# A change to a kernel

A Trainium2 kernel in Tile. Each change is traced through the code before it is run; then its result is given, and at the end why.

## The inputs

From the reference program:

~~~python
kernel_name = 'mk_macaron_d2_jaxref_r4_a1a2ec'
~~~

The reference program's inputs, by name, type and shape:

~~~text
L0_attn_x: float32 [8, 512, 256]
L0_attn_Wv: float32 [256, 256]
L0_attn_Wk: float32 [256, 256]
L0_attn_bk: float32 [256]
L0_attn_Wq: float32 [256, 256]
L0_attn_bq: float32 [256]
L0_attn_Wo: float32 [256, 256]
L0_ffn_w_gate: float32 [704, 256]
L0_ffn_w_up: float32 [704, 256]
L0_ffn_w_down: float32 [256, 704]
L1_attn_wq: float32 [256, 256]
L1_attn_aq: float32 [16, 256]
L1_attn_bq: float32 [256, 16]
L1_attn_wk: float32 [256, 256]
L1_attn_ak: float32 [16, 256]
L1_attn_bk: float32 [256, 16]
L1_attn_wv: float32 [256, 256]
L1_attn_av: float32 [16, 256]
L1_attn_bv: float32 [256, 16]
L1_attn_wo: float32 [256, 256]
L1_attn_ao: float32 [16, 256]
L1_attn_bo: float32 [256, 16]
L1_ffn_gamma_x: float32 [256]
L1_ffn_gamma_slot: float32 [256]
L1_ffn_slot_embeds: float32 [8, 128, 256]
L1_ffn_w1: float32 [256, 1024]
L1_ffn_w2: float32 [1024, 256]
~~~

## The kernel

This version passes the check below.

~~~python
from contextlib import ExitStack
import numpy as np
import concourse.bacc as bacc
import concourse.bass as bass
import concourse.tile as tile
from concourse import mybir
from concourse._compat import with_exitstack
from concourse.bass_utils import run_bass_kernel_spmd
from concourse.masks import make_causal_mask, make_identity
FP = mybir.dt.float32
I32 = mybir.dt.int32
AF = mybir.ActivationFunctionType
ALU = mybir.AluOpType
AX = mybir.AxisListType
PSUM = bass.MemoryType.PSUM
P = 128
D = 256
KD = D // P
S = 512
NT = S // P
FF = 704
FH = FF // 2
NFC = (FF + P - 1) // P
HEADS = 16
HD = D // HEADS
HPT = P // HD
RANK = 16
SLOTS = 1024
NS = SLOTS // P
HID = 1024
NH = HID // P
DECAY = 0.99
LN_EPS = 1e-5
NORM_EPS = 1e-12
QBLK = 16
SHRINK = 1.0 - 2.0**-22
ROUND = 1.5 * 2.0**22
EXPONENT = 0x7F800000
STAGES = ("ffn", "retention", "ffn", "moe", "attention", "moe")
@with_exitstack
def macaron(ctx: ExitStack, tc: tile.TileContext, a: dict, out: bass.AP):
    nc = tc.nc
    B = out.shape[0]
    const = ctx.enter_context(tc.tile_pool(name="const", bufs=1))
    xres = ctx.enter_context(tc.tile_pool(name="xres", bufs=1))
    small = ctx.enter_context(tc.tile_pool(name="small", bufs=4))
    psum = ctx.enter_context(tc.tile_pool(name="psum", bufs=1, space=PSUM))
    def bank(name):
        return psum.tile([P, 512], FP, tag="one", name=name, bufs=4)
    def banks(name):
        return psum.tile([P, 2, 512], FP, tag="two", name=name, bufs=2)
    xs = []
    for b in range(B):
        xb = xres.tile([P, NT, D], FP, tag=f"x{b}", name=f"x{b}")
        xs.append(xb)
    def load_x(b):
        nc.sync.dma_start(out=xs[b], in_=a["L0_attn_x"][b].rearrange("(c p) d -> p c d", p=P))
    def weight(name, shape, src):
        t = const.tile(shape, FP, tag=name, name=name)
        nc.sync.dma_start(out=t, in_=src)
        return t
    def rows(src):
        return src.rearrange("(c p) d -> p c d", p=P)
    ident = const.tile([P, P], FP, tag="ident", name="ident")
    make_identity(nc, ident)
    causal = const.tile([P, P], FP, tag="causal", name="causal")
    make_causal_mask(nc, causal, mask_val=-1e30)
    neghalf = const.tile([P, NS], FP, tag="neghalf", name="neghalf")
    nc.gpsimd.memset(neghalf, -0.5)
    load_x(0)
    def power(src, n, name):
        r = small.tile([P, NS], FP, tag="power", name=name)
        nc.gpsimd.tensor_tensor(out=r[:, :n], in0=src, in1=neghalf[:, :n], op=ALU.pow)
        return r[:, :n]
    def moments(b, name):
        st = small.tile([P, NT, 6], FP, tag="st", name=f"st_{name}")
        mv = small.tile([P, NT, 2], FP, tag="mv", name=f"mv_{name}")
        for c in range(NT):
            nc.vector.bn_stats(out=st[:, c, :], in_=xs[b][:, c, :])
            nc.vector.bn_aggr(out=mv[:, c, :], in_=st[:, c, :])
        ve = small.tile([P, NT], FP, tag="ve", name=f"ve_{name}")
        nc.vector.tensor_scalar(ve, mv[:, :, 1], LN_EPS, None, ALU.add)
        return mv, power(ve, NT, f"rstd_{name}")
    def centred(dst, b, mv, scale):
        for c in range(NT):
            nc.vector.tensor_scalar(
                dst[:, c, :], xs[b][:, c, :], mv[:, c, 0:1], scale[:, c : c + 1], ALU.subtract, ALU.mult
            )
    def tokens_to_columns(dst, src, name, scale=None, copy=None):
        for d in range(KD):
            ps = bank(f"tr_{name}_{d}")
            for c in range(NT):
                nc.tensor.transpose(ps[:, c * P : (c + 1) * P], src[:, c, d * P : (d + 1) * P], ident)
            if scale is None:
                nc.scalar.copy(dst[:, d, :], ps)
            else:
                nc.vector.tensor_scalar(dst[:, d, :], ps, scale[:, d : d + 1], None, ALU.mult)
    def layernorm_columns(pool, b, name):
        mv, rstd = moments(b, name)
        y = pool.tile([P, NT, D], FP, tag="y", name=f"y_{name}")
        centred(y, b, mv, rstd)
        yT = pool.tile([P, KD, S], FP, tag="yT", name=f"yT_{name}")
        tokens_to_columns(yT, y, name)
        return yT
    def quantise(pool, v, name):
        w = v.shape[1]
        n = w // QBLK
        v3 = v.rearrange("p (n k) -> p n k", k=QBLK)
        amax = pool.tile([P, n], FP, tag=f"amax{n}", name=f"amax_{name}")
        nc.vector.tensor_reduce(amax, v3, AX.X, ALU.max, apply_absolute_value=True)
        scale = pool.tile([P, n], FP, tag=f"scale{n}", name=f"scale_{name}")
        nc.vector.tensor_scalar(scale, amax, 1.0 / 6.0, 1e-12, ALU.mult, ALU.max)
        rec = pool.tile([P, n], FP, tag=f"rec{n}", name=f"rec_{name}")
        nc.vector.reciprocal(rec, scale)
        nc.vector.tensor_scalar(rec, rec, SHRINK, None, ALU.mult)
        nc.vector.tensor_tensor(v3, v3, rec.unsqueeze(2).to_broadcast([P, n, QBLK]), ALU.mult)
        e = pool.tile([P, w], FP, tag=f"e{n}", name=f"e_{name}")
        nc.vector.tensor_scalar(e.bitcast(I32), v.bitcast(I32), EXPONENT, None, ALU.bitwise_and)
        nc.vector.tensor_scalar(e, e, 1.0, None, ALU.max)
        nc.vector.scalar_tensor_tensor(v, e, ROUND, v, ALU.mult, ALU.add)
        nc.vector.scalar_tensor_tensor(v, e, -ROUND, v, ALU.mult, ALU.add)
        nc.vector.tensor_tensor(v3, v3, scale.unsqueeze(2).to_broadcast([P, n, QBLK]), ALU.mult)
    w_in = const.tile([P, KD, 2 * FF], FP, tag="w_in", name="w_in")
    w_dn = const.tile([P, NFC, D], FP, tag="w_dn", name="w_dn")
    seT = const.tile([P, KD, SLOTS], FP, tag="seT", name="seT")
    lora = {}
    with tc.tile_pool(name="prep", bufs=1) as prep:
        nw = 2 * FF // P
        full, rest = FF // P, FF % P
        gu = prep.tile([P, nw, D], FP, tag="gu", name="gu")
        wg, wu = a["L0_ffn_w_gate"], a["L0_ffn_w_up"]
        nc.sync.dma_start(out=gu[:, :full, :], in_=rows(wg[: full * P]))
        nc.sync.dma_start(out=gu[:rest, full, :], in_=wg[full * P :])
        nc.sync.dma_start(out=gu[rest:, full, :], in_=wu[: P - rest])
        nc.sync.dma_start(out=gu[:, full + 1 :, :], in_=rows(wu[P - rest :]))
        dn = prep.tile([P, KD, FF], FP, tag="dn", name="dn")
        nc.sync.dma_start(out=dn, in_=rows(a["L0_ffn_w_down"]))
        for b in range(1, B):
            load_x(b)
        Wq = weight("Wq", [P, KD, D], rows(a["L0_attn_Wq"]))
        Wk = weight("Wk", [P, KD, D], rows(a["L0_attn_Wk"]))
        Wv = weight("Wv", [P, KD, D], rows(a["L0_attn_Wv"]))
        Wo = weight("Wo", [P, KD, D], rows(a["L0_attn_Wo"]))
        bq = weight("bq", [P, KD], a["L0_attn_bq"].rearrange("(c p) -> p c", p=P))
        bk = weight("bk", [P, KD], a["L0_attn_bk"].rearrange("(c p) -> p c", p=P))
        decT = weight("decT", [P, P], a["decay_T"])
        dec0 = weight("dec0", [P, P], a["decay_first"])
        decl = weight("decl", [P, 1], a["decay_last"])
        hmask = weight("hmask", [P, HPT], a["head_mask"])
        gx = weight("gx", [P, KD], a["L1_ffn_gamma_x"].rearrange("(c p) -> p c", p=P))
        gs = weight("gs", [P, KD], a["L1_ffn_gamma_slot"].rearrange("(c p) -> p c", p=P))
        w1 = weight("w1", [P, KD, HID], rows(a["L1_ffn_w1"]))
        w2 = weight("w2", [P, NH, D], rows(a["L1_ffn_w2"]))
        se = prep.tile([P, NS, D], FP, tag="se", name="se")
        nc.sync.dma_start(out=se, in_=a["L1_ffn_slot_embeds"].rearrange("c p d -> p c d"))
        quantise(prep, gu.rearrange("p c d -> p (c d)"), "gu")
        for c in range(nw):
            ps = bank(f"gut_{c}")
            for d in range(KD):
                nc.tensor.transpose(ps[:, d * P : (d + 1) * P], gu[:, c, d * P : (d + 1) * P], ident)
            nc.scalar.copy(
                w_in[:, :, c * P : (c + 1) * P], ps[:, : KD * P].rearrange("p (d n) -> p d n", d=KD)
            )
        quantise(prep, dn.rearrange("p c d -> p (c d)"), "dn")
        for c in range(NFC):
            k = min(P, FF - c * P)
            ps = bank(f"dnt_{c}")
            for d in range(KD):
                nc.tensor.transpose(ps[:k, d * P : (d + 1) * P], dn[:, d, c * P : c * P + k], ident)
            nc.scalar.copy(w_dn[:k, c, :], ps[:k, :D])
        for n in "qkvo":
            wT = prep.tile([P, KD, D], FP, tag="wT", name=f"wT_{n}", bufs=2)
            nc.sync.dma_start(out=wT, in_=rows(a[f"L1_attn_w{n}"]))
            la = prep.tile([RANK, D], FP, tag="la", name=f"la_{n}", bufs=2)
            nc.sync.dma_start(out=la, in_=a[f"L1_attn_a{n}"])
            lb = prep.tile([RANK, D], FP, tag="lb", name=f"lb_{n}", bufs=2)
            nc.sync.dma_start(out=lb, in_=a[f"L1_attn_b{n}"])
            eff = const.tile([P, KD, D], FP, tag=f"eff{n}", name=f"eff{n}")
            ps = bank(f"lora_{n}")
            for d in range(KD):
                nc.tensor.matmul(
                    ps[:, d * D : (d + 1) * D], la[:, d * P : (d + 1) * P], lb, start=True, stop=True
                )
            nc.vector.scalar_tensor_tensor(
                eff, ps.rearrange("p (c d) -> p c d", c=KD), 1.0 / RANK, wT, ALU.mult, ALU.add
            )
            lora[n] = eff
        ss = prep.tile([P, NS], FP, tag="ss", name="ss")
        sq = prep.tile([P, D], FP, tag="sq", name="sq")
        for c in range(NS):
            nc.scalar.activation(sq, se[:, c, :], AF.Square, accum_out=ss[:, c : c + 1])
        nc.vector.tensor_scalar(ss, ss, NORM_EPS**2, None, ALU.max)
        rn = power(ss, NS, "rn_se")
        for c in range(NS):
            nc.vector.tensor_scalar(
                se[:, c, :], se[:, c, :], rn[:, c : c + 1], float(D) ** 0.5, ALU.mult, ALU.mult
            )
        for h in range(NS // NT):
            tokens_to_columns(
                seT[:, :, h * S : (h + 1) * S], se[:, h * NT : (h + 1) * NT, :], f"se{h}", scale=gs
            )
    def ffn(tag):
        with tc.tile_pool(name=f"ffn{tag}", bufs=2) as pool:
            for b in range(B):
                nm = f"f{tag}_{b}"
                mv, rstd = moments(b, nm)
                y = pool.tile([P, NT, D], FP, tag="y", name=f"y_{nm}")
                centred(y, b, mv, rstd)
                quantise(pool, y.rearrange("p c d -> p (c d)"), f"x_{nm}")
                yT = pool.tile([P, KD, S], FP, tag="yT", name=f"yT_{nm}")
                tokens_to_columns(yT, y, nm)
                for g in range(NT // 2):
                    h = pool.tile([P, 2, FF], FP, tag="h", name=f"h_{nm}_{g}")
                    for c in range(2):
                        t = 2 * g + c
                        for f in range(2):
                            gate = bank(f"gate_{nm}_{t}_{f}")
                            up = bank(f"up_{nm}_{t}_{f}")
                            for ps, off in ((gate, 0), (up, FF)):
                                for d in range(KD):
                                    nc.tensor.matmul(
                                        ps[:, :FH],
                                        yT[:, d, t * P : (t + 1) * P],
                                        w_in[:, d, off + f * FH : off + (f + 1) * FH],
                                        start=(d == 0),
                                        stop=(d == KD - 1),
                                    )
                            sil = pool.tile([P, FH], FP, tag="sil", name=f"sil_{nm}_{t}_{f}")
                            nc.scalar.activation(sil, gate[:, :FH], AF.Silu)
                            nc.vector.tensor_tensor(h[:, c, f * FH : (f + 1) * FH], sil, up[:, :FH], ALU.mult)
                    quantise(pool, h.rearrange("p c f -> p (c f)"), f"h_{nm}_{g}")
                    hT = pool.tile([P, NFC, 2 * P], FP, tag="hT", name=f"hT_{nm}_{g}")
                    for f in range(NFC):
                        k = min(P, FF - f * P)
                        ps = bank(f"hTp_{nm}_{g}_{f}")
                        for c in range(2):
                            nc.tensor.transpose(ps[:k, c * P : (c + 1) * P], h[:, c, f * P : f * P + k], ident)
                        nc.scalar.copy(hT[:k, f, :], ps[:k, : 2 * P])
                    ps = bank(f"dn_{nm}_{g}")
                    for c in range(2):
                        for f in range(NFC):
                            k = min(P, FF - f * P)
                            nc.tensor.matmul(
                                ps[:, c * D : (c + 1) * D],
                                hT[:k, f, c * P : (c + 1) * P],
                                w_dn[:k, f, :],
                                start=(f == 0),
                                stop=(f == NFC - 1),
                            )
                    xv = xs[b][:, 2 * g : 2 * g + 2, :]
                    nc.vector.scalar_tensor_tensor(
                        xv, ps.rearrange("p (c d) -> p c d", c=2), 0.5, xv, ALU.mult, ALU.add
                    )
    def project(dst_bank, yT, w, o):
        for d in range(KD):
            nc.tensor.matmul(
                dst_bank, w[:, d, o * P : (o + 1) * P], yT[:, d, :], start=(d == 0), stop=(d == KD - 1)
            )
    def project_tokens(dst, yT, w, t):
        for d in range(KD):
            nc.tensor.matmul(
                dst, yT[:, d, t * P : (t + 1) * P], w[:, d, :], start=(d == 0), stop=(d == KD - 1)
            )
    def retention(tag):
        block_decay = DECAY**P
        with tc.tile_pool(name=f"ret{tag}", bufs=2) as pool:
            for b in range(B):
                nm = f"r{tag}_{b}"
                yT = layernorm_columns(pool, b, nm)
                qT = pool.tile([P, KD, S], FP, tag="qT", name=f"qT_{nm}")
                kT = pool.tile([P, KD, S], FP, tag="kT", name=f"kT_{nm}")
                for o in range(KD):
                    for dst, w, bias in ((qT, Wq, bq), (kT, Wk, bk)):
                        ps = bank(f"qk_{nm}_{o}")
                        project(ps, yT, w, o)
                        nc.scalar.activation(dst[:, o, :], ps, AF.Sigmoid, bias=bias[:, o : o + 1])
                v = pool.tile([P, NT, D], FP, tag="v", name=f"v_{nm}")
                vd = pool.tile([P, NT - 1, D], FP, tag="vd", name=f"vd_{nm}")
                for g in range(NT // 2):
                    ps = bank(f"v_{nm}_{g}")
                    for c in range(2):
                        project_tokens(ps[:, c * D : (c + 1) * D], yT, Wv, 2 * g + c)
                    nc.scalar.activation(
                        v[:, 2 * g : 2 * g + 2, :], ps.rearrange("p (c d) -> p c d", c=2), AF.Copy, scale=1.0 - DECAY
                    )
                nc.vector.tensor_scalar(vd, v[:, : NT - 1, :], decl, None, ALU.mult)
                qd = pool.tile([P, KD, NT - 1, P], FP, tag="qd", name=f"qd_{nm}")
                for o in range(KD):
                    nc.vector.tensor_tensor(
                        qd[:, o],
                        qT[:, o, P:].rearrange("p (n t) -> p n t", t=P),
                        dec0.unsqueeze(1).to_broadcast([P, NT - 1, P]),
                        ALU.mult,
                    )
                k = pool.tile([P, NT - 1, D], FP, tag="k", name=f"k_{nm}")
                for n in range(NT - 1):
                    ps = bank(f"k_{nm}_{n}")
                    for o in range(KD):
                        nc.tensor.transpose(ps[:, o * P : (o + 1) * P], kT[:, o, n * P : (n + 1) * P], ident)
                    nc.scalar.copy(k[:, n, :], ps[:, :D])
                ps = bank(f"a_{nm}")
                for n in range(NT):
                    sl = slice(n * P, (n + 1) * P)
                    for o in range(KD):
                        nc.tensor.matmul(ps[:, sl], kT[:, o, sl], qT[:, o, sl], start=(o == 0), stop=(o == KD - 1))
                aT = pool.tile([P, NT, P], FP, tag="aT", name=f"aT_{nm}")
                nc.vector.tensor_tensor(
                    aT,
                    ps.rearrange("p (n t) -> p n t", t=P),
                    decT.unsqueeze(1).to_broadcast([P, NT, P]),
                    ALU.mult,
                )
                kv = pool.tile([P, NT - 1, KD, D], FP, tag="kv", name=f"kv_{nm}")
                for n in range(NT - 1):
                    ps = bank(f"kv_{nm}_{n}")
                    for o in range(KD):
                        nc.tensor.matmul(
                            ps[:, o * D : (o + 1) * D], k[:, n, o * P : (o + 1) * P], vd[:, n, :], start=True, stop=True
                        )
                    ps3 = ps.rearrange("p (o d) -> p o d", o=KD)
                    if n == 0:
                        nc.vector.tensor_copy(kv[:, n], ps3)
                    else:
                        nc.vector.scalar_tensor_tensor(kv[:, n], kv[:, n - 1], block_decay, ps3, ALU.mult, ALU.add)
                ytT = pool.tile([P, KD, S], FP, tag="ytT", name=f"ytT_{nm}")
                for o in range(KD):
                    vs = slice(o * P, (o + 1) * P)
                    ps = bank(f"yt_{nm}_{o}")
                    for n in range(NT):
                        sl = slice(n * P, (n + 1) * P)
                        nc.tensor.matmul(ps[:, sl], v[:, n, vs], aT[:, n, :], start=True, stop=(n == 0))
                        if n > 0:
                            for d in range(KD):
                                nc.tensor.matmul(
                                    ps[:, sl], kv[:, n - 1, d, vs], qd[:, d, n - 1, :], start=False, stop=(d == KD - 1)
                                )
                    nc.scalar.copy(ytT[:, o, :], ps)
                for g in range(NT // 2):
                    ps = bank(f"o_{nm}_{g}")
                    for c in range(2):
                        project_tokens(ps[:, c * D : (c + 1) * D], ytT, Wo, 2 * g + c)
                    xv = xs[b][:, 2 * g : 2 * g + 2, :]
                    nc.vector.tensor_tensor(xv, xv, ps.rearrange("p (c d) -> p c d", c=2), ALU.add)
    def moe(tag):
        nh = SLOTS // S
        with tc.tile_pool(name=f"moe{tag}", bufs=2) as pool:
            for b in range(B):
                nm = f"m{tag}_{b}"
                mv, rstd = moments(b, nm)
                nsq = small.tile([P, NT], FP, tag="nsq", name=f"nsq_{nm}")
                nc.vector.tensor_tensor(nsq, rstd, rstd, ALU.mult)
                nc.vector.tensor_tensor(nsq, nsq, mv[:, :, 1], ALU.mult)
                nc.vector.tensor_scalar(nsq, nsq, float(D), NORM_EPS**2, ALU.mult, ALU.max)
                rn = power(nsq, NT, f"rn_{nm}")
                cs = small.tile([P, NT], FP, tag="cs", name=f"cs_{nm}")
                nc.vector.scalar_tensor_tensor(cs, rstd, float(D) ** 0.5, rn, ALU.mult, ALU.mult)
                y = pool.tile([P, NT, D], FP, tag="y", name=f"y_{nm}")
                centred(y, b, mv, cs)
                yT = pool.tile([P, KD, S], FP, tag="yT", name=f"yT_{nm}")
                tokens_to_columns(yT, y, nm, scale=gx)
                procs = []
                for half in range(nh):
                    dsp = pool.tile([P, NT, S], FP, tag="dsp", name=f"dsp_{nm}_{half}")
                    for jj in range(NT):
                        j = half * NT + jj
                        ps = bank(f"lt_{nm}_{j}")
                        for d in range(KD):
                            nc.tensor.matmul(
                                ps, seT[:, d, j * P : (j + 1) * P], yT[:, d, :], start=(d == 0), stop=(d == KD - 1)
                            )
                        nmax = small.tile([P, 1], FP, tag="nmax", name=f"nmaxt_{nm}_{j}")
                        nc.vector.tensor_reduce(nmax, ps, AX.X, ALU.max, negate=True)
                        ex = pool.tile([P, S], FP, tag="ex", name=f"ex_{nm}_{j}")
                        esum = small.tile([P, 1], FP, tag="esum", name=f"esumt_{nm}_{j}")
                        nc.scalar.activation(ex, ps, AF.Exp, bias=nmax, accum_out=esum)
                        rs = small.tile([P, 1], FP, tag="rs", name=f"rst_{nm}_{j}")
                        nc.vector.reciprocal(rs, esum)
                        nc.vector.tensor_scalar(ex, ex, rs, None, ALU.mult)
                        pt = bank(f"dt_{nm}_{j}")
                        for i in range(NT):
                            nc.tensor.transpose(pt[:, i * P : (i + 1) * P], ex[:, i * P : (i + 1) * P], ident)
                        nc.vector.tensor_copy(
                            dsp[:, :, jj * P : (jj + 1) * P], pt.rearrange("p (i n) -> p i n", i=NT)
                        )
                    slT = pool.tile([P, KD, S], FP, tag="slT", name=f"slT_{nm}_{half}")
                    for d in range(KD):
                        ps = bank(f"sl_{nm}_{half}_{d}")
                        for i in range(NT):
                            nc.tensor.matmul(
                                ps, y[:, i, d * P : (d + 1) * P], dsp[:, i, :], start=(i == 0), stop=(i == NT - 1)
                            )
                        nc.vector.tensor_scalar(slT[:, d, :], ps, gx[:, d : d + 1], None, ALU.mult)
                    hids = []
                    for n in range(NH):
                        ps = bank(f"h_{nm}_{half}_{n}")
                        project(ps, slT, w1, n)
                        hid = pool.tile([P, S], FP, tag="hid", name=f"hid_{nm}_{half}_{n}", bufs=12)
                        nc.scalar.activation(hid, ps, AF.Gelu)
                        hids.append(hid)
                    for jj in range(NT):
                        ps = bank(f"p_{nm}_{half}_{jj}")
                        for n in range(NH):
                            nc.tensor.matmul(
                                ps[:, :D],
                                hids[n][:, jj * P : (jj + 1) * P],
                                w2[:, n, :],
                                start=(n == 0),
                                stop=(n == NH - 1),
                            )
                        proc = pool.tile([P, D], FP, tag="proc", name=f"proc_{nm}_{half}_{jj}", bufs=12)
                        nc.scalar.copy(proc, ps[:, :D])
                        procs.append(proc)
                for i in range(NT):
                    ps = banks(f"l_{nm}_{i}")
                    for half in range(nh):
                        for d in range(KD):
                            nc.tensor.matmul(
                                ps[:, half, :],
                                yT[:, d, i * P : (i + 1) * P],
                                seT[:, d, half * S : (half + 1) * S],
                                start=(d == 0),
                                stop=(d == KD - 1),
                            )
                    nmax = small.tile([P, 1], FP, tag="nmax", name=f"nmax_{nm}_{i}")
                    nc.vector.tensor_reduce(nmax, ps, AX.XY, ALU.max, negate=True)
                    ex = pool.tile([P, nh, S], FP, tag="exc", name=f"exc_{nm}_{i}")
                    esum = small.tile([P, 1], FP, tag="esum", name=f"esum_{nm}_{i}")
                    nc.scalar.activation(ex, ps, AF.Exp, bias=nmax, accum_out=esum)
                    rs = small.tile([P, 1], FP, tag="rs", name=f"rs_{nm}_{i}")
                    nc.vector.reciprocal(rs, esum)
                    nc.vector.tensor_scalar(rs, rs, 0.5, None, ALU.mult)
                    pt = banks(f"ct_{nm}_{i}")
                    for j in range(NS):
                        sl = slice((j % NT) * P, (j % NT + 1) * P)
                        nc.tensor.transpose(pt[:, j // NT, sl], ex[:, j // NT, sl], ident)
                    cmb = pool.tile([P, nh, S], FP, tag="cmb", name=f"cmb_{nm}_{i}", bufs=4)
                    nc.vector.tensor_copy(cmb, pt)
                    po = bank(f"mo_{nm}_{i}")
                    for j in range(NS):
                        sl = slice((j % NT) * P, (j % NT + 1) * P)
                        nc.tensor.matmul(
                            po[:, :D], cmb[:, j // NT, sl], procs[j], start=(j == 0), stop=(j == NS - 1)
                        )
                    xv = xs[b][:, i, :]
                    nc.vector.scalar_tensor_tensor(xv, po[:, :D], rs, xv, ALU.mult, ALU.add)
    def attention(tag):
        with tc.tile_pool(name=f"att{tag}", bufs=2) as pool:
            for b in range(B):
                nm = f"a{tag}_{b}"
                yT = layernorm_columns(pool, b, nm)
                v = pool.tile([P, NT, D], FP, tag="v", name=f"v_{nm}")
                for g in range(NT // 2):
                    ps = bank(f"v_{nm}_{g}")
                    for c in range(2):
                        project_tokens(ps[:, c * D : (c + 1) * D], yT, lora["v"], 2 * g + c)
                    nc.scalar.copy(v[:, 2 * g : 2 * g + 2, :], ps.rearrange("p (c d) -> p c d", c=2))
                cx = pool.tile([P, NT, D], FP, tag="cx", name=f"cx_{nm}")
                for o in range(KD):
                    psq = bank(f"q_{nm}_{o}")
                    project(psq, yT, lora["q"], o)
                    qm = pool.tile([P, HPT, S], FP, tag="qm", name=f"qm_{nm}_{o}")
                    for h in range(HPT):
                        if h % 2:
                            nc.scalar.mul(qm[:, h, :], psq, hmask[:, h : h + 1])
                        else:
                            nc.vector.tensor_scalar(qm[:, h, :], psq, hmask[:, h : h + 1], None, ALU.mult)
                    psk = bank(f"k_{nm}_{o}")
                    project(psk, yT, lora["k"], o)
                    kT = pool.tile([P, S], FP, tag="kT", name=f"kT_{nm}_{o}")
                    nc.scalar.copy(kT, psk)
                    for i in range(NT):
                        w = (i + 1) * P
                        hb = S // w
                        esum = small.tile([P, HPT], FP, tag="esum8", name=f"esum_{nm}_{o}_{i}")
                        pc = bank(f"c_{nm}_{o}_{i}")
                        for g in range(HPT // (2 * hb)):
                            ng = f"{nm}_{o}_{i}_{g}"
                            h0 = g * 2 * hb
                            ps = banks(f"s_{ng}")
                            ps4 = ps[:, :, : hb * w].rearrange("p u (h w) -> p u h w", h=hb)
                            for h in range(2 * hb):
                                nc.tensor.matmul(
                                    ps4[:, h // hb, h % hb, :],
                                    qm[:, h0 + h, i * P : w],
                                    kT[:, :w],
                                    start=True,
                                    stop=True,
                                )
                            dg = ps4[:, :, :, i * P : w]
                            nc.vector.tensor_tensor(
                                dg,
                                dg,
                                causal.unsqueeze(1).unsqueeze(1).to_broadcast([P, 2, hb, P]),
                                ALU.add,
                            )
                            nmax = small.tile([P, 2, hb], FP, tag=f"nmax{hb}", name=f"nmax_{ng}")
                            nc.vector.tensor_reduce(nmax, ps4, AX.X, ALU.max, negate=True)
                            pr = pool.tile([P, 2 * hb, w], FP, tag="pr", name=f"pr_{ng}")
                            for h in range(2 * hb):
                                nc.scalar.activation(
                                    pr[:, h, :],
                                    ps4[:, h // hb, h % hb, :],
                                    AF.Exp,
                                    bias=nmax[:, h // hb, h % hb : h % hb + 1],
                                    accum_out=esum[:, h0 + h : h0 + h + 1],
                                )
                            blocks = [(h, j) for h in range(2 * hb) for j in range(i + 1)]
                            for at in range(0, len(blocks), 4):
                                some = blocks[at : at + 4]
                                pt = bank(f"pt_{ng}_{at}")
                                for m, (h, j) in enumerate(some):
                                    nc.tensor.transpose(
                                        pt[:, m * P : (m + 1) * P], pr[:, h, j * P : (j + 1) * P], ident
                                    )
                                pT = pool.tile([P, S], FP, tag="pT", name=f"pT_{ng}_{at}", bufs=3)
                                n = len(some) * P
                                if at % 8:
                                    nc.scalar.copy(pT[:, :n], pt[:, :n])
                                else:
                                    nc.vector.tensor_copy(pT[:, :n], pt[:, :n])
                                for m, (h, j) in enumerate(some):
                                    hh = h0 + h
                                    hd = slice((o * HPT + hh) * HD, (o * HPT + hh + 1) * HD)
                                    nc.tensor.matmul(
                                        pc[:, hh * HD : (hh + 1) * HD],
                                        pT[:, m * P : (m + 1) * P],
                                        v[:, j, hd],
                                        start=(j == 0),
                                        stop=(j == i),
                                    )
                        rs = small.tile([P, HPT], FP, tag="rs8", name=f"rs_{nm}_{o}_{i}")
                        nc.vector.reciprocal(rs, esum)
                        nc.vector.tensor_tensor(
                            cx[:, i, o * P : (o + 1) * P].rearrange("p (h d) -> p h d", d=HD),
                            pc[:, :P].rearrange("p (h d) -> p h d", d=HD),
                            rs.unsqueeze(2).to_broadcast([P, HPT, HD]),
                            ALU.mult,
                        )
                cxT = pool.tile([P, KD, S], FP, tag="cxT", name=f"cxT_{nm}")
                tokens_to_columns(cxT, cx, f"cx_{nm}")
                for g in range(NT // 2):
                    ps = bank(f"o_{nm}_{g}")
                    for c in range(2):
                        project_tokens(ps[:, c * D : (c + 1) * D], cxT, lora["o"], 2 * g + c)
                    xv = xs[b][:, 2 * g : 2 * g + 2, :]
                    nc.vector.tensor_tensor(xv, xv, ps.rearrange("p (c d) -> p c d", c=2), ALU.add)
    stages = {"ffn": ffn, "retention": retention, "moe": moe, "attention": attention}
    for n, name in enumerate(STAGES):
        stages[name](n)
    for b in range(B):
        nc.sync.dma_start(out=out[b].rearrange("(c p) d -> p c d", p=P), in_=xs[b])
_TRANSPOSED = [f"L1_attn_{m}{n}" for m in "wb" for n in "qkvo"]
def _constants():
    t = np.arange(P, dtype=np.float64)
    ahead = t[None, :] - t[:, None]
    own = np.arange(P)[:, None] // HD == np.arange(HPT)[None, :]
    return {
        "decay_T": np.where(ahead >= 0, DECAY ** np.maximum(ahead, 0), 0.0),
        "decay_first": np.broadcast_to(DECAY**t, (P, P)),
        "decay_last": (DECAY ** (P - 1 - t) * DECAY)[:, None],
        "head_mask": np.where(own, HD**-0.5, 0.0),
    }
def kernel(**inputs):
    nc = bacc.Bacc("TRN2", target_bir_lowering=False, num_devices=1)
    arrays = {}
    for name, v in inputs.items():
        v = np.asarray(v)
        arrays[name] = np.ascontiguousarray(v.T if name in _TRANSPOSED else v)
    for name, v in _constants().items():
        arrays[name] = np.ascontiguousarray(v, dtype=np.float32)
    args = {
        name: nc.dram_tensor(f"in_{name}", v.shape, mybir.dt.from_np(v.dtype), kind="ExternalInput").ap()
        for name, v in arrays.items()
    }
    out = nc.dram_tensor("out_0", inputs["L0_attn_x"].shape, FP, kind="ExternalOutput").ap()
    with tile.TileContext(nc) as tc:
        macaron(tc, args, out)
    r = run_bass_kernel_spmd(nc, [{f"in_{name}": v for name, v in arrays.items()}], core_ids=[0])
    return r.results[0]["out_0"]
~~~

## The check

Each version is built for the chip and then run in the instruction-level simulator with its race detector on. The run must end, and the outputs must be finite and agree with the reference within bounds. A version can fail by a data race, a semaphore race, a deadlock, NaN or inf, wrong values, a read of memory that it has not written, or a refusal by the build. The simulator fills memory that was never written with NaN and refuses most reads of bytes that still belong to an earlier tile. Tile gives a tile its slot at its first write; tiles of one tag take their slots in the order in which the code first writes them, while other ready work may be reordered; a deadlock over slots is found when the kernel is built.

## Change 1, to the kernel above

~~~diff
--- before.py
+++ after.py
@@ -147,6 +147,14 @@
         dec0 = weight("dec0", [P, P], a["decay_first"])
         decl = weight("decl", [P, 1], a["decay_last"])
         hmask = weight("hmask", [P, HPT], a["head_mask"])
+        half = const.tile([P, 2], FP, tag="half", name="half")
+        nc.vector.tensor_reduce(half, hmask.rearrange("p (r u) -> p u r", u=2), AX.X, ALU.add)
+        mark = const.tile([P, 2], FP, tag="mark", name="mark")
+        id3 = ident.rearrange("p (r f) -> p f r", f=32)
+        for u in range(2):
+            nc.vector.tensor_reduce(mark[:, u : u + 1], id3[:, HD * (1 - u), :], AX.X, ALU.add)
+        unmark = const.tile([P, 2], FP, tag="unmark", name="unmark")
+        nc.vector.tensor_scalar(unmark, mark, -1.0, 1.0, ALU.mult, ALU.add)
         gx = weight("gx", [P, KD], a["L1_ffn_gamma_x"].rearrange("(c p) -> p c", p=P))
         gs = weight("gs", [P, KD], a["L1_ffn_gamma_slot"].rearrange("(c p) -> p c", p=P))
         w1 = weight("w1", [P, KD, HID], rows(a["L1_ffn_w1"]))
@@ -444,98 +452,123 @@
                     xv = xs[b][:, i, :]
                     nc.vector.scalar_tensor_tensor(xv, po[:, :D], rs, xv, ALU.mult, ALU.add)
     def attention(tag):
+        NG = HPT // 2
+        VW = HD + 1
         with tc.tile_pool(name=f"att{tag}", bufs=2) as pool:
+            nm_all = pool.tile([P, 2 * KD, NT, P], FP, tag="nm", name=f"nm_{tag}", bufs=1)
+            nc.gpsimd.memset(nm_all, 0.0)
+            vas = []
+            for u in range(2):
+                va = pool.tile([P, NT, HEADS * VW + 16], FP, tag=f"va{u}", name=f"va{u}_{tag}", bufs=1)
+                nc.gpsimd.memset(va, 1.0)
+                vas.append(va)
             for b in range(B):
                 nm = f"a{tag}_{b}"
                 yT = layernorm_columns(pool, b, nm)
-                v = pool.tile([P, NT, D], FP, tag="v", name=f"v_{nm}")
+                va = vas[b % 2]
                 for g in range(NT // 2):
                     ps = bank(f"v_{nm}_{g}")
                     for c in range(2):
                         project_tokens(ps[:, c * D : (c + 1) * D], yT, lora["v"], 2 * g + c)
-                    nc.scalar.copy(v[:, 2 * g : 2 * g + 2, :], ps.rearrange("p (c d) -> p c d", c=2))
-                cx = pool.tile([P, NT, D], FP, tag="cx", name=f"cx_{nm}")
+                    for c in range(2):
+                        nc.scalar.copy(
+                            va[:, 2 * g + c, : HEADS * VW].rearrange("p (h e) -> p h e", e=VW)[:, :, :HD],
+                            ps[:, c * D : (c + 1) * D].rearrange("p (h e) -> p h e", e=HD),
+                        )
+                ctx = pool.tile([P, 2 * KD, S], FP, tag="ctx", name=f"ctx_{nm}")
                 for o in range(KD):
                     psq = bank(f"q_{nm}_{o}")
                     project(psq, yT, lora["q"], o)
-                    qm = pool.tile([P, HPT, S], FP, tag="qm", name=f"qm_{nm}_{o}")
-                    for h in range(HPT):
-                        if h % 2:
-                            nc.scalar.mul(qm[:, h, :], psq, hmask[:, h : h + 1])
-                        else:
-                            nc.vector.tensor_scalar(qm[:, h, :], psq, hmask[:, h : h + 1], None, ALU.mult)
                     psk = bank(f"k_{nm}_{o}")
                     project(psk, yT, lora["k"], o)
-                    kT = pool.tile([P, S], FP, tag="kT", name=f"kT_{nm}_{o}")
-                    nc.scalar.copy(kT, psk)
-                    for i in range(NT):
-                        w = (i + 1) * P
-                        hb = S // w
-                        esum = small.tile([P, HPT], FP, tag="esum8", name=f"esum_{nm}_{o}_{i}")
-                        pc = bank(f"c_{nm}_{o}_{i}")
-                        for g in range(HPT // (2 * hb)):
-                            ng = f"{nm}_{o}_{i}_{g}"
-                            h0 = g * 2 * hb
-                            ps = banks(f"s_{ng}")
-                            ps4 = ps[:, :, : hb * w].rearrange("p u (h w) -> p u h w", h=hb)
-                            for h in range(2 * hb):
+                    qv, kv = [], []
+                    for u in range(2):
+                        k_ = pool.tile([P, S], FP, tag="kv", name=f"kv_{nm}_{o}_{u}", bufs=4)
+                        nc.scalar.activation(
+                            k_, psk, AF.Identity, scale=unmark[:, u : u + 1], bias=mark[:, u : u + 1]
+                        )
+                        q_ = pool.tile([P, S], FP, tag="qv", name=f"qv_{nm}_{o}_{u}", bufs=4)
+                        nc.vector.tensor_scalar(q_, psq, half[:, u : u + 1], None, ALU.mult)
+                        qv.append(q_)
+                        kv.append(k_)
+                    for u in range(2):
+                        n2 = 2 * o + u
+                        nu = f"{nm}_{o}_{u}"
+                        q_, k_ = qv[u], kv[u]
+                        for i in range(NT):
+                            w = (i + 1) * P
+                            for g in range(NG // 2):
+                                ps = banks(f"s_{nu}_{i}_{g}")
+                                for c in range(2):
+                                    r = slice(32 * (2 * g + c), 32 * (2 * g + c + 1))
+                                    nc.tensor.matmul(
+                                        ps[:, c, :w], q_[r, i * P : w], k_[r, :w], start=True, stop=True
+                                    )
+                                dg = ps[:, :, i * P : w]
+                                nc.vector.tensor_tensor(
+                                    dg, dg, causal.unsqueeze(1).to_broadcast([P, 2, P]), ALU.add
+                                )
+                                nc.vector.tensor_reduce(
+                                    nm_all[:, n2, i, :].rearrange("p (r f) -> p r f", f=32)[
+                                        :, 2 * g : 2 * g + 2, HD * (1 - u)
+                                    ],
+                                    ps[:, :, :w],
+                                    AX.X,
+                                    ALU.max,
+                                    negate=True,
+                                )
+                        pm = bank(f"pm_{nu}")
+                        for i in range(NT):
+                            nc.tensor.transpose(pm[:, i * P : (i + 1) * P], nm_all[:, n2, i, :], ident)
+                        nc.vector.tensor_tensor(q_, q_, pm, ALU.add)
+                        pc = bank(f"c_{nu}")
+                        for j in range(NT):
+                            w = S - j * P
+                            for r in range(NG):
+                                hd = o * HPT + 2 * r + u
+                                rs = slice(32 * r, 32 * (r + 1))
+                                ps = bank(f"st_{nu}_{j}_{r}")
                                 nc.tensor.matmul(
-                                    ps4[:, h // hb, h % hb, :],
-                                    qm[:, h0 + h, i * P : w],
-                                    kT[:, :w],
-                                    start=True,
-                                    stop=True,
+                                    ps[:, :w], k_[rs, j * P : (j + 1) * P], q_[rs, j * P :], start=True, stop=True
                                 )
-                            dg = ps4[:, :, :, i * P : w]
+                                pT = pool.tile([P, S], FP, tag="pT", name=f"pT_{nu}_{j}_{r}", bufs=8)
+                                nc.scalar.activation(pT[:, :w], ps[:, :w], AF.Exp)
+                                nc.gpsimd.affine_select(
+                                    out=pT[:, :P],
+                                    in_=pT[:, :P],
+                                    pattern=[[1, P]],
+                                    compare_op=ALU.is_ge,
+                                    fill=0.0,
+                                    base=0,
+                                    channel_multiplier=-1,
+                                )
+                                nc.tensor.matmul(
+                                    pc[rs, j * P :],
+                                    va[:, j, hd * VW : hd * VW + 32],
+                                    pT[:, :w],
+                                    start=(j == 0),
+                                    stop=(j == NT - 1),
+                                )
+                        nc.scalar.copy(ctx[:, n2, :], pc)
+                cx = pool.tile([P, NT, D], FP, tag="cx", name=f"cx_{nm}")
+                for i in range(NT):
+                    ps = bank(f"ct_{nm}_{i}")
+                    for n2 in range(2 * KD):
+                        nc.tensor.transpose(
+                            ps[:, n2 * P : (n2 + 1) * P], ctx[:, n2, i * P : (i + 1) * P], ident
+                        )
+                    p4 = ps.rearrange("p (n r f) -> p n r f", n=2 * KD, f=32)
+                    rs = small.tile([P, 2 * KD, NG], FP, tag="rs16", name=f"rs_{nm}_{i}")
+                    nc.vector.reciprocal(rs, p4[:, :, :, HD])
+                    for o in range(KD):
+                        for u in range(2):
+                            n2 = 2 * o + u
                             nc.vector.tensor_tensor(
-                                dg,
-                                dg,
-                                causal.unsqueeze(1).unsqueeze(1).to_broadcast([P, 2, hb, P]),
-                                ALU.add,
+                                cx[:, i, o * P : (o + 1) * P].rearrange("p (r v e) -> p v r e", v=2, e=HD)[:, u],
+                                p4[:, n2, :, :HD],
+                                rs[:, n2, :].unsqueeze(2).to_broadcast([P, NG, HD]),
+                                ALU.mult,
                             )
-                            nmax = small.tile([P, 2, hb], FP, tag=f"nmax{hb}", name=f"nmax_{ng}")
-                            nc.vector.tensor_reduce(nmax, ps4, AX.X, ALU.max, negate=True)
-                            pr = pool.tile([P, 2 * hb, w], FP, tag="pr", name=f"pr_{ng}")
-                            for h in range(2 * hb):
-                                nc.scalar.activation(
-                                    pr[:, h, :],
-                                    ps4[:, h // hb, h % hb, :],
-                                    AF.Exp,
-                                    bias=nmax[:, h // hb, h % hb : h % hb + 1],
-                                    accum_out=esum[:, h0 + h : h0 + h + 1],
-                                )
-                            blocks = [(h, j) for h in range(2 * hb) for j in range(i + 1)]
-                            for at in range(0, len(blocks), 4):
-                                some = blocks[at : at + 4]
-                                pt = bank(f"pt_{ng}_{at}")
-                                for m, (h, j) in enumerate(some):
-                                    nc.tensor.transpose(
-                                        pt[:, m * P : (m + 1) * P], pr[:, h, j * P : (j + 1) * P], ident
-                                    )
-                                pT = pool.tile([P, S], FP, tag="pT", name=f"pT_{ng}_{at}", bufs=3)
-                                n = len(some) * P
-                                if at % 8:
-                                    nc.scalar.copy(pT[:, :n], pt[:, :n])
-                                else:
-                                    nc.vector.tensor_copy(pT[:, :n], pt[:, :n])
-                                for m, (h, j) in enumerate(some):
-                                    hh = h0 + h
-                                    hd = slice((o * HPT + hh) * HD, (o * HPT + hh + 1) * HD)
-                                    nc.tensor.matmul(
-                                        pc[:, hh * HD : (hh + 1) * HD],
-                                        pT[:, m * P : (m + 1) * P],
-                                        v[:, j, hd],
-                                        start=(j == 0),
-                                        stop=(j == i),
-                                    )
-                        rs = small.tile([P, HPT], FP, tag="rs8", name=f"rs_{nm}_{o}_{i}")
-                        nc.vector.reciprocal(rs, esum)
-                        nc.vector.tensor_tensor(
-                            cx[:, i, o * P : (o + 1) * P].rearrange("p (h d) -> p h d", d=HD),
-                            pc[:, :P].rearrange("p (h d) -> p h d", d=HD),
-                            rs.unsqueeze(2).to_broadcast([P, HPT, HD]),
-                            ALU.mult,
-                        )
                 cxT = pool.tile([P, KD, S], FP, tag="cxT", name=f"cxT_{nm}")
                 tokens_to_columns(cxT, cx, f"cx_{nm}")
                 for g in range(NT // 2):
~~~

### Trace

1. The diff, hunk by hunk.
 - Setup: adds const tiles `half`, `mark`, `unmark`, each [128, 2], derived from `hmask` and `ident`.
 - `attention` head: adds `nm_all` [128,4,4,128] and two `va` tiles [128,4,288], each with bufs=1 and a GpSimd memset.
 - V copy: lands in 17-wide head slots of `va`.
 - Q/K: the eight `qm` copies become two `qv` and two `kv` tiles (bufs 4).
 - First score pass: K=32 matmuls into `banks`, mask, negated maxima into `nm_all`.
 - `pm` (tag "one"): transposed maxima are added to `q_`.
 - Second pass: transposed scores, Exp, `affine_select`, matmul into `pc` by quadrant, copy to `ctx`.
 - Tail: transposes `ctx`, divides by the sum, writes `cx`.

2. Names. `half` in `moe` is that function's own loop variable, so `attention` closes over the const tile. `ctx = pool.tile(...)` is local to `attention`, which makes no `enter_context` call. `rs` is first a slice and later a tile; the tile is created before the division that uses it. `kv` is reset to a list for each `o`. No name is read before it is bound.

3. Setup values. `hmask` view "p (r u) -> p u r" is [128,2,4]; summing over r gives `half[p,u]` = 0.25 when (p//16)%2 == u, else 0. `id3[:, HD*(1-u), :]` selects ident columns 32r+16(1-u), shape [128,4]. The sum is 1 on partitions 16, 48, 80, 112 for u=0 and on 0, 32, 64, 96 for u=1. `unmark` = 1 - `mark`. The hmask DMA and `make_identity` write these bytes earlier, and Tile tracks the reads.

4. Q and K. `k_` = `psk*unmark + mark`: the marked row becomes 1 and all others keep k. `q_` = `psq*half[u]`: the other head's 16 rows, including the marked row, become 0. Does the neighbouring head leak into the first scores? Its k rows meet q = 0, and the marked row gives 0*1. For u=0, r=0, the 32-row contraction is therefore exactly head 0; for u=1, r=3, it is head 7 of that `o`. The ScalarE operands are a PSUM input and [P,1] scale and bias, which the Trainium skill's ScalarE page allows.

5. First score pass. At i=0, g=0, partitions 0:32 write `ps[:,0,:128]` and 32:64 write `ps[:,1,:128]`. At i=3, g=1, partitions 64:96 and 96:128 fill two 512-column banks. Do two row tiles collide in one bank? The PSUM page says different row tiles must not write one bank concurrently. Here c selects separate 2 KiB banks, and a reused slot waits for the vector reduction that read the old tile. Partition start 96 is legal: the Trainium skill's TensorE page lists 0/32/64/96 for row and column tiles.

6. Maxima. The mask add has one PSUM tensor input, `dg`, and the SBUF `causal`. The reduction input is [128,2,w]; the output slice `[:, 2*g:2*g+2, HD*(1-u)]` is [128,2]. For n2=0, positions 16, 48, 80, 112 receive -max; every other position keeps the memset 0. The next batch overwrites exactly these positions, so no stale value remains elsewhere. The transpose reads only written bytes, and four transposes fill all of `pm`.

7. `nc.vector.tensor_tensor(q_, q_, pm, ALU.add)` changes only marked rows: 0 + (-max[q]). First-pass matmuls read `q_` earlier in code, so the write waits for them. In the second pass the marked row contributes 1 * (-max[q]), so `ps` holds score - max[q], with keys on partitions.

8. Second pass at j=0, r=0: w=512, all queries. At j=3, r=3: w=128, queries 384:512. `pT[:, :w]` is written before either reader. `affine_select` keeps f - p >= 0, i.e. query >= key inside the diagonal block; later columns are all causal. It runs on GpSimd over SBUF only. Can Exp overflow on a masked pair? Masked keys are not under the row maximum, so a gap over about 88 would give inf before the fill. Normalised inputs and the 0.25 scale make that unlikely, though the inputs' range is not printed; a small risk stays.

9. Accumulation in `pc`. Four groups sit in one bank, on partitions 0:32, 32:64, 64:96, 96:128. Does r=1's `start` at j=0 clear r=0's bits? The Trainium skill's PSUM page says the zero region is the bank times the quadrants written, and groups in different quadrants are independent. Each quadrant's j=0 matmul covers columns 0:512; j=1..3 add to 128:, 256:, 384:. These have K=128, so they share one row tile while their column tiles differ. Columns 0:128 get only one matmul, the right count for query block 0.

10. `va` bounds. For hd=15 the slice is 255:287, inside 288. Column 16 of each slice is the memset 1, giving the denominator; columns 17:32 are finite neighbouring values or ones, never used. Copies write only `[:, :, :HD]`, so the ones persist when `vas[b % 2]` is reused.

11. Slots. Could `pc` block the four "one" slots? First writes run pm, st(0,0), pc, st(0,1), and so on. `pc` keeps one slot and the st tiles use the remaining three, each freed by its Exp. The earlier code likewise held `pc` across seven `pt` banks at i=3, which a strict rotation over four slots could not do, so slots come from the free pool. `psq` and `psk` are released by the kv/qv writes; they are first written only after every earlier st tile has a slot. `kv`/`qv` have four buffers, two `o` trips. pT's eight buffers are freed by matmuls into `pc`. No cycle appears.

12. Space. The attention pool: nm 8 KiB, va 9, y 8, yT 8, ctx 16, kv 8, qv 8, pT 16, cx 8, cxT 8, about 97 KiB. The unchanged moe pool is about 104 KiB: y 8, yT 8, dsp 16, ex 4, slT 8, hid 24, proc 12, exc 8, cmb 16. Attention does not set the peak, and const growth is three tiny tiles.

13. Output. Transposed `ctx` puts query on partitions and 32r+f on columns. `p4[:,:,:,HD]` is the sum, near or above 1. The destination view "p (r v e) -> p v r e" indexed by u addresses head 2r+u, [128,4,16], matching `p4[:, n2, :, :HD]` and the broadcast `rs`. One PSUM input per instruction. Every `cx` byte is written over i, o, u before `tokens_to_columns` reads it.

14. Weighing: no fault was found. The riskiest new access is `pc[rs, j * P :]`, four accumulation groups in one bank; it closes because `rs = slice(32 * r, 32 * (r + 1))` gives each a quadrant. Residual risks are a builder rule on partition 96 and the Exp range. The forecast is a pass.

Verdict before the run: it passes the check (chance of passing: 80 in 100).

### Result

The version produced NaN or inf.

~~~text
NonfiniteError: dt.float32@st_a4_0_0_0_0_0_9280_set:[[512, 128], [1, 512]]_acted has 16 nonfinite elements, 0.0244140625%
~~~

## Trying a fix

Step 8 found it: Exp overflows on masked pairs. The message's `st_a4_0_0_0_0_0` is block j=0, r=0, and its 16 nonfinite elements are 0.0244140625% of [128, 512]. A repair must bound the diagonal block before Exp; no other Exp here lacks a true maximum.

~~~diff
--- before.py
+++ after.py
@@ -533,4 +533,5 @@
                                 )
                                 pT = pool.tile([P, S], FP, tag="pT", name=f"pT_{nu}_{j}_{r}", bufs=8)
+                                nc.vector.tensor_scalar(ps[:, :P], ps[:, :P], 1.0, None, ALU.min)
                                 nc.scalar.activation(pT[:, :w], ps[:, :w], AF.Exp)
                                 nc.gpsimd.affine_select(
~~~

Allowed scores lie at or below their row maximum up to rounding, so a bound of 1.0 leaves them alone; masked ones give at most e before `affine_select` zeroes them. Columns from 128 on are all causal. The patch adds one in-place VectorE access to each `st` bank and no space. Faults in `pc`'s quadrant groups or the tail, which the failing run may not have reached, remain the main risk. Chance of passing: 86 in 100.

The patched version passed the check.

The pass confirms that the diagonal block's exponents were the fault, and the run got through the `pc` groups and the tail; the patched version was not run on a chip. The bound removes the inf between Exp and `affine_select` and leaves the change whole; by the code, what the matmul reads from `pT` is the same with and without it, as long as no allowed score exceeds 1.0. It gives up the direct step from matmul to Exp: VectorE now stands between them for each `st` bank. An allowed score of the diagonal block that came out wrongly above 1.0 would also be clipped. No other Exp needs mending.

## Why change 1 failed

The deciding rule is fp32 arithmetic, read from the code, with the simulator's finiteness check: an exponent needs a bound before Exp, whatever `affine_select` writes afterwards. The original kernel added `causal` to `dg` before both the maximum and Exp. On a chip (not run) the code points to checker only: every masked element is replaced by `fill=0.0` before the matmul reads `pT`.

The trace in hindsight. Step 8 asked the right question, "Can Exp overflow on a masked pair?", then called it unlikely because of "Normalised inputs and the 0.25 scale". Neither bounds a score: layernorm gives `yT` token vectors of length about 16, but `lora["q"]` and `lora["k"]` multiply them without any normalisation, and 0.25 only shrinks the product.

The printed code shows the missing bound. The maxima are reduced after `dg` receives `causal`, while `k_[rs, j * P : (j + 1) * P]` against `q_[rs, j * P :]` includes the masked triangle of the diagonal block. Query 0 is the plainest case: its maximum is the score of key 0 alone, yet 127 future keys are exponentiated against it. How many overflow depends on the values of the inputs and weights.

Step 14 then ranked the `pc` quadrants as the riskiest access, although step 9 had closed them, and left Exp as a residual. The patched version, with those groups unchanged, passed.

To carry over. When a causal mask moves from before Exp to after it, check that the masked exponents are still bounded, by a maximum that covers the masked pairs or by a clamp such as the patch's. If the maximum covers allowed keys only and there is no other bound, the activation can produce inf even though it is later overwritten.
